# A change to a kernel

A Trainium2 kernel in raw Bass. Each change is traced through the code before it is run; then its result is given, and at the end why.

## The inputs

From the reference program:

~~~python
kernel_name = 'mk_flamingo_gated_d1_seqx_r4_4389c5'
~~~

The reference program's inputs, by name, type and shape:

~~~text
x: float32 [8, 256, 256]
ctx_1024: float32 [8, 256, 256]
mask_BxS2_bf1: bool [8, 256]
mask_BxSxS2_bf1: bool [8, 256, 256]
g_xattn: float32 [1]
g_ffn: float32 [1]
L0_xattn_Wq: float32 [256, 256]
L0_xattn_Wk: float32 [256, 256]
L0_xattn_Wv: float32 [256, 256]
L0_xattn_Wo: float32 [256, 256]
L0_xattn_bo: float32 [256]
L0_ffn_clip_x: float32 [1]
L0_ffn_clip_down: float32 [1]
L0_ffn_w_gate: float32 [704, 256]
L0_ffn_w_up: float32 [704, 256]
L0_ffn_w_down: float32 [256, 704]
~~~

## The kernel

This version passes the check below. Parts that the changes do not touch are left out, as marked.

~~~python
from contextlib import ExitStack
import concourse.bass as bass
from concourse import mybir
P = 128
ALU = mybir.AluOpType
ACT = mybir.ActivationFunctionType
AX = mybir.AxisListType
F32 = mybir.dt.float32
BF16 = mybir.dt.bfloat16
U8 = mybir.dt.uint8
MAGIC = 12582912.0
QMAX = 127.0
MASKED = 1e30
EPS = 1e-5
class Chain:
    def __init__(self, engine, sem):
        self.engine, self.sem, self.base, self.n = engine, sem, 0, 0
    def then(self, instruction):
        instruction.then_inc(self.sem, 1)
        self.n += 1
        return self.base + self.n
    def wait(self):
        self.engine.wait_ge(self.sem, self.base + self.n)
    def step(self, instruction):
        self.then(instruction)
        self.wait()
    def loop(self, i, per_iteration):
        self.before = self.base + self.n
        self.per = per_iteration
        self.base, self.n = self.before + i * per_iteration, 0
    def end(self, iterations):
        assert self.n == self.per, (self.n, self.per)
        self.base, self.n = self.before + iterations * self.per, 0
def flamingo_block(nc, x, ctx_in, mask_rows, mask_full, g_xattn, g_ffn, Wq, Wk, Wv, Wo, bo,
                   clip_x, clip_down, w_gate, w_up, w_down, out):
    B, S, E = x.shape
    I = w_gate.shape[0]
    H = 16
    D = E // H
    EC = E // P
    QC = S // P
    NT = B * QC
    T = B * S
    IC = -(-I // P)
    ILAST = I - (IC - 1) * P
    GROUPS = H // 4
    TERM_GROUPS = ((0, 3, 0), (3, 2, 1), (5, 1, 2))
    HI, MID, LO = (0, 2), (1, 1), (2, 0)
    KR = 6 * D
    KM = KR + 2
    HH = H // 2
    NCH = 4
    CW = T // NCH
    CT = CW // P
    PE_AT = {("pv", 3): H + 1, "max_tr": 1, ("back", 3): H + 3, ("pv", 0): 5, "att_tr": H + 5, "out": H + 7,
             ("pv", 1): 9, "next_max_tr": 9, ("back", 0): 11, ("pv", 2): 13, ("back", 1): 13, ("back", 2): H}
    DVE_AT = {("rec", 0): 12, ("div", 0): 13, ("rec", 1): 14, ("div", 1): 14, ("rec", 2): H, ("div", 2): H + 1,
              ("div", 3): H + 5, ("rec", 3): H + 4, "residual": H + 8, ("stats", 0): H + 10, ("stats", 1): H + 11,
              "means": H + 12, "row_max": H + 15}
    ACT_AT = {("ot", 3): H + 1, "max": 1, ("ot", 0): 7, "att": H + 5, ("ot", 1): 11, "next_max": 9, ("ot", 2): 13}
    POOL_CHUNKS, DVE_CHUNKS = (1, 4), (0, 2, 3, 5)
    SCALE = float(D) ** -0.5
    assert E == 2 * P and S == 2 * P and D == 16 and CW == 512
    scratch = nc.dram_tensor("qk_parts", (B, 2, 3, E, S), BF16).ap()
    x_dram = x.rearrange("b (c p) e -> p (b c) e", p=P)
    ctx_dram = ctx_in.rearrange("b (c p) e -> p (b c) e", p=P)
    out_dram = out.rearrange("b (c p) e -> p (b c) e", p=P)
    with ExitStack() as stack:
        def sb(name, shape, dt=F32):
            return stack.enter_context(nc.sbuf_tensor(name, shape, dt))
        def pb(name, shape, dt=F32):
            return stack.enter_context(nc.psum_tensor(name, shape, dt))
        def sem(name):
            return stack.enter_context(nc.semaphore(name))
        x_rows = sb("x_rows", [P, NT, E])
        w_t = sb("w_t", [P, 4, EC, E])
        v_all = sb("v_all", [P, NT, E])
        v_cur = sb("v_cur", [P, 2, QC, H, 2 * D])
        mask_u8 = sb("mask_u8", [P, NT, S], U8)
# ... lines 80 to 90 left out
        wd_scale = sb("wd_scale", [P, E])
        wd_diag = sb("wd_diag", [P, EC, P])
        neg_max = sb("neg_max", [P, 2, QC, H])
        max_f = sb("max_f", [HH, 2, S])
        max_parts = sb("max_parts", [HH, 2, 2, S], BF16)
        rec = sb("rec", [P, 2, QC, 4])
        stats1 = sb("stats1", [P, 2, QC, 6])
        mv1 = sb("mv1", [P, 2, QC, 2])
        rs1 = sb("rs1", [P, 2, QC])
        newton = sb("newton", [P, 3, QC])
        minus_half = sb("minus_half", [P, QC])
        stats2 = sb("stats2", [P, QC, 6])
        mv2_now = sb("mv2_now", [P, QC, 2])
        mv2 = sb("mv2", [P, NT, 2])
        rs2 = sb("rs2", [P, NT])
        row_max = sb("row_max", [P, NT])
        scal = sb("scal", [P, 24])
        mask_sum = sb("mask_sum", [P, NT])
        mask_all = sb("mask_all", [P, 1])
        full_rows = sb("full_rows", [P, 1], mybir.dt.int32)
        pad_u8 = sb("pad_u8", [NT, P], U8)
        pad_f = sb("pad_f", [NT, P])
        magic = sb("magic", [P, 1])
        minus_masked = sb("minus_masked", [P, 1])
        poison = sb("poison", [P, NT])
        gate_x = sb("gate_x", [P, NT])
        w_amax = sb("w_amax", [P, 2 * IC + EC])
        w_scale = sb("w_scale", [P, 2 * IC + EC])
        w_inv = sb("w_inv", [P, 2 * IC + EC])
        w_scale_x = sb("w_scale_x", [P, 2 * IC])
        h_max = sb("h_max", [P, NCH * IC])
        x_shift = sb("x_shift", [P, NT])
        big = sb("big", [P, IC * T])
        words = 2 * H * S // 2
        q_st = big[:, 0:words].bitcast(BF16).rearrange("p (a h s) -> p a h s", a=2, h=H)
        k_st = big[:, words:2 * words].bitcast(BF16).rearrange("p (a h s) -> p a h s", a=2, h=H)
        ctx_rows = big[:, 2 * words:2 * words + 2 * QC * E].rearrange("p (a c e) -> p a c e", a=2, c=QC)
        p_buf = big[:, 2 * words:2 * words + HH * QC * S].rearrange("p (h c s) -> p h c s", h=HH, c=QC)
        h_all = big[:, :].rearrange("p (c t) -> p c t", c=IC)
        arena = sb("arena", [P, 8192])
        used = [0]
        def part(size, first=False):
            used[0] = size if first else used[0] + size
            assert used[0] <= 8192
            return arena[:, used[0] - size:used[0]]
        w_rows = part(4 * EC * E, True).rearrange("p (w c e) -> p w c e", w=4, c=EC)
        xn = part(2 * QC * E).rearrange("p (a c e) -> p a c e", a=2, c=QC)
        xn_t = part(2 * EC * S).rearrange("p (a n) -> p a n", a=2)
        ctx_t = part(2 * EC * S).rearrange("p (a n) -> p a n", a=2)
        parts = part(2 * 2 * 3 * EC * S // 2).bitcast(BF16).rearrange("p (a w k n) -> p a w k n", a=2, w=2, k=3)
        resid = sb("resid", [P, 2, 2, EC * S])
        o_t = part(2 * S, True).rearrange("p (a s) -> p a s", a=2)
        att = part(2 * QC * E).rearrange("p (a c e) -> p a c e", a=2, c=QC)
        att_t = part(EC * S).rearrange("p (c s) -> p c s", c=EC)
        centred = part(QC * E).rearrange("p (c e) -> p c e", c=QC)
        xq = part(2 * CT * E, True).rearrange("p (a t e) -> p a t e", a=2, t=CT)
        xq_b = part(CT * E // 2).bitcast(BF16).rearrange("p (t e) -> p t e", t=CT)
        xq_t = part(EC * T // 2).bitcast(BF16).rearrange("p (c t) -> p c t", c=EC)
        silu = part(3 * CW).rearrange("p (a t) -> p a t", a=3)
        up_scaled = part(CW)
        h_round = wgu_rows[:].rearrange("p g c e -> p (g c e)").rearrange(
            "p (a c t) -> p a c t", a=CT, c=IC)
        hq = part(IC * T // 2, True).bitcast(BF16).rearrange("p (c t) -> p c t", c=IC)
        bank_a = pb("bank_a", [P, 2, 512])
        bank_b = pb("bank_b", [P, 4, 512])
        bank_o = pb("bank_o", [P, 512])
        bank_m = pb("bank_m", [P, 512])
        spare = (bank_o, bank_m)
        x_in = [sem(f"x_in{p}") for p in range(2)]
        c_in = [sem(f"c_in{p}") for p in range(2)]
        w_in = [sem(f"w_in{w}") for w in range(4)]
        ffn_w_in, mask_in, pad_in, small_in = sem("ffn_w_in"), sem("mask_in"), sem("pad_in"), sem("small_in")
        parts_out = [sem(f"parts_out{p}") for p in range(2)]
        stack_in = [[sem(f"stack_in{p}{h}") for h in range(2)] for p in range(2)]
        max_in = [sem(f"max_in{h}") for h in range(2)]
        stored = sem("stored")
        idents, consts, ones_rows = sem("idents"), sem("consts"), sem("ones_rows")
        w_tr, w_ready = sem("w_tr"), sem("w_ready")
        tanhs, tg_ready = sem("tanhs"), sem("tg_ready")
        mask_ready, pad_ready = sem("mask_ready"), sem("pad_ready")
        gate_ready, carrier = sem("gate_ready"), sem("carrier")
        all_ready, full_counted, full_ready = sem("all_ready"), sem("full_counted"), sem("full_ready")
        stats_done, rstd_done, xn_ready = sem("stats_done"), sem("rstd_done"), sem("xn_ready")
        xt_done, ct_done = sem("xt_done"), sem("ct_done")
        xn_t_ready, ctx_t_ready = sem("xn_t_ready"), sem("ctx_t_ready")
        q_done, k_done, v_done = sem("q_done"), sem("k_done"), sem("v_done")
        hi_done, mid_done, lo_done = sem("hi_done"), sem("mid_done"), sem("lo_done")
        res_done = sem("res_done")
        v_stored = sem("v_stored")
        w_scaled, w_rounded, w_whole = sem("w_scaled"), sem("w_rounded"), sem("w_whole")
        wq_tr, wq_ready = sem("wq_tr"), sem("wq_ready")
        diag_ready, diag_done, wd_scale_ready = sem("diag_ready"), sem("diag_done"), sem("wd_scale_ready")
        a_done, max_done = sem("a_done"), sem("max_done")
        mt_done, mf_done, mp_done = sem("mt_done"), sem("mf_done"), sem("mp_done")
        s_done, exp_done = sem("s_done"), sem("exp_done")
        v_ready = sem("v_ready")
        pv_done, ot_done = sem("pv_done"), sem("ot_done")
        ot_tr, nrm_done = sem("ot_tr"), sem("nrm_done")
        at_tr, at_done = sem("at_tr"), sem("at_done")
        wo_done, x_res_ready, x2_done = sem("wo_done"), sem("x_res_ready"), sem("x2_done")
        means_done, centre_done = sem("means_done"), sem("centre_done")
        row_done = sem("row_done")
        rs2_ready, amax_part, amax_spread, scale_ready = (
            sem("rs2_ready"), sem("amax_part"), sem("amax_spread"), sem("scale_ready"))
        poison_sum, x_over_scale = sem("poison_sum"), sem("x_over_scale")
        xq_ready, xq_tr, xq_t_ready = sem("xq_ready"), sem("xq_tr"), sem("xq_t_ready")
        pool_h_done, up_copied, pool_x = sem("pool_h_done"), sem("up_copied"), sem("pool_x")
        gate_done, up_done, silu_done, h_done = sem("gate_done"), sem("up_done"), sem("silu_done"), sem("h_done")
        pad_zero, h_scale_ready = sem("pad_zero"), sem("h_scale_ready")
        y_rounded, y_free, hq_ready = sem("y_rounded"), sem("y_free"), sem("hq_ready")
        down_done, y_scaled, out_ready = sem("down_done"), sem("y_scaled"), sem("out_ready")
        out_last = sem("out_last")
        dve_chain, pool_chain = sem("dve_chain"), sem("pool_chain")
        G, CLIP, TG, EXPC, SIG = (scal[:, n:n + 2] for n in (0, 2, 4, 6, 8))
        AMAX, S_X, INV_X, HMAX, S_H, INV_H, OUT_S, PSUM_, PALL, TMP, TMP2 = (scal[:, n:n + 1] for n in range(10, 21))
        block = stack.enter_context(nc.Block())
        def tiles(b):
            return slice(QC * b, QC * b + QC) if isinstance(b, int) else bass.ds(b * QC, QC)
        def tile(t):
            return slice(t, t + 1) if isinstance(t, int) else bass.ds(t, 1)
        def at_head(places, h, b, p, first=False, ahead=True):
            return [(what, b - 1, 1 - p) if at >= H else (what, b, p) for what, at in places.items()
                    if at == h + H and not first or at == h and (ahead or "next" not in what)]
        def leftover(places):
            return [what for what, at in sorted(places.items(), key=lambda x: x[1]) if at >= H]
        def w_load(queue, n, w):
            queue.dma_start(w_rows[:, n], w.rearrange("(c p) e -> p c e", p=P)).then_inc(w_in[n], 16)
        def ctx_load(queue, b):
            if b >= 2:
                queue.wait_ge(ct_done, b - 1)
            queue.dma_start(ctx_rows[:, b % 2], ctx_dram[:, tiles(b)]).then_inc(c_in[b % 2], 16)
        def product_free(n, c):
            if c in POOL_CHUNKS:
                return pool_h_done, 2 * n + (c // 3 + 1)
            return h_done, 4 * n + (DVE_CHUNKS.index(c) + 1)
        def alone(engine):
            engine.sem_inc(carrier, 1)
        def pairs(engine, first, last, step):
            with engine.Fori(0, (last - first + 1) // 2) as i:
                step(i * 2 + first, first % 2, i)
                step(i * 2 + (first + 1), 1 - first % 2, i)
        @block.sync
        def _(sp):
            def x_load(b):
                if b >= 2:
                    sp.wait_ge(x_in[b % 2], 16 * (b // 2))
                sp.dma_start(x_rows[:, tiles(b)], x_dram[:, tiles(b)]).then_inc(x_in[b % 2], 16)
            for p in range(2):
                sp.sem_inc(parts_out[p], 16)
            x_load(0)
            w_load(sp, 0, Wq)
            x_load(1)
            ctx_load(sp, 1)
            x_load(2)
            x_load(3)
            ctx_load(sp, 2)
            x_load(4)
            ctx_load(sp, 3)
            for n, v in enumerate((g_xattn, g_ffn, clip_x, clip_down)):
                sp.dma_start(scal[:, n:n + 1], v.partition_broadcast(P)).then_inc(small_in, 16)
            sp.dma_start(tg_bo[:], bo.partition_broadcast(P)).then_inc(small_in, 16)
            sp.dma_start(pad_u8[:], mask_rows.rearrange("b (c p) -> (b c) p", p=P)).then_inc(pad_in, 16)
            for g, w in enumerate((w_gate, w_up)):
                sp.dma_start(wgu_rows[:, g, 0:IC - 1],
                              w[0:(IC - 1) * P].rearrange("(c p) e -> p c e", p=P)).then_inc(ffn_w_in, 16)
                sp.dma_start(wgu_rows[0:ILAST, g, IC - 1], w[(IC - 1) * P:I]).then_inc(ffn_w_in, 16)
            sp.dma_start(wd_rows[:], w_down.rearrange("(c p) i -> p c i", p=P)).then_inc(ffn_w_in, 16)
            for b in range(5, B):
                x_load(b)
            w_load(sp, 3, Wo)
            def stack_load(b, p, half):
                h = slice(HH * half, HH * half + HH)
                parts_of = [scratch[tile(b), w].rearrange("a k (d h) s -> (a k d) h s", h=H) for w in range(2)]
                done = stack_in[p][half]
                for at, n, k in TERM_GROUPS:
                    sp.dma_start(q_st[at * D:(at + n) * D, p, h], parts_of[0][0:n * D, h]).then_inc(done, 16)
                    sp.dma_start(k_st[at * D:(at + n) * D, p, h], parts_of[1][k * D:(k + n) * D, h]
                                 ).then_inc(done, 16)
            def max_rows(b, p, half):
                sp.wait_ge(mp_done, 2 * b + half + 1)
                for k in range(2):
                    sp.dma_start(q_st[KR + k:KR + k + 1, p, HH * half:HH * half + HH],
                                 max_parts[:, half, k]).then_inc(max_in[half], 16)
            for b in range(B):
                if b == 6:
                    max_rows(0, 0, 0)
                sp.wait_ge(mid_done, 2 * b + 2)
                sp.wait_ge(lo_done, 2 * b + 2)
                sp.dma_start(scratch[b].rearrange("w k (c p) s -> p (w k c) s", p=P),
                             parts[:, b % 2].rearrange("p w k (c s) -> p (w k c) s", c=EC)
                             ).then_inc(parts_out[b % 2], 16)
                if b + 4 < B:
                    ctx_load(sp, b + 4)
                if 1 <= b <= 4:
                    first, half = divmod(b - 1, 2)
                    sp.wait_ge(parts_out[first], 32)
                    stack_load(first, first, half)
            for p in range(2):
                sp.wait_ge(parts_out[p], 16 + 16 * B // 2)
            def step(b, p, i=None, ahead=True, after=True):
                max_rows(b, p, 1)
                if after:
                    sp.wait_ge(s_done, H * b + HH)
                    stack_load(b + 2, p, 0)
                if ahead:
                    max_rows(b + 1, 1 - p, 0)
                if after:
                    sp.wait_ge(s_done, H * b + H)
                    stack_load(b + 2, p, 1)
            step(0, 0)
            step(1, 1)
            pairs(sp, 2, 5, step)
            step(6, 0, after=False)
            step(7, 1, ahead=False, after=False)
            with sp.Fori(0, B - 1) as b:
                sp.wait_ge(out_ready, b + 1)
                sp.dma_start(out_dram[:, tiles(b)], x_rows[:, tiles(b)]).then_inc(stored, 16)
            sp.wait_ge(out_last, 1)
            sp.dma_start(out_dram[:, tiles(B - 1)], x_rows[:, tiles(B - 1)]).then_inc(stored, 16)
            sp.wait_ge(stored, 16 * B)
        @block.gpsimd
        def _(pool):
            chain = Chain(pool, pool_chain)
            pool.memset(ident_f[:], 0.0).then_inc(idents, 1)
            pool.memset(ident_b[:], 0.0).then_inc(idents, 1)
            pool.wait_ge(idents, 2)
            for m in (ident_f, ident_b):
                pool.affine_select(out=m[:], in_=m[:], compare_op=ALU.not_equal, fill=1.0, base=0,
                                   pattern=[[-1, P]], channel_multiplier=1).then_inc(idents, 1)
            chain.step(pool.memset(minus_half[:], -0.5))
            pool.sem_inc(rs2_ready, 1)
            pool.memset(wd_t[ILAST:P, IC - 1], 0.0).then_inc(pad_zero, 1)
            pool.wait_ge(pad_zero, 1)
            def rstd(y, var, v, t, out):
                alone(pool)
                chain.step(pool.tensor_scalar(v, var, EPS, None, ALU.add))
                chain.step(pool.tensor_tensor(y, v, minus_half[:], ALU.pow))
                chain.step(pool.tensor_tensor(t, v, y, ALU.mult))
                chain.step(pool.tensor_tensor(v, t, y, ALU.mult))
                alone(pool)
                chain.step(pool.tensor_scalar(t, v, -0.5, 1.5, ALU.mult, ALU.add))
                alone(pool)
                return pool.tensor_tensor(out, y, t, ALU.mult)
            def project_rstd(b, p, i=None):
                pool.wait_ge(stats_done, b + 1)
                rstd(rs1[:, p], mv1[:, p, :, 1], newton[:, 0], newton[:, 1], rs1[:, p]).then_inc(rstd_done, 1)
            def lo_parts(b, p):
                for w in range(2):
                    pool.wait_ge(mid_done, 2 * b + w + 1)
                    pool.tensor_tensor(parts[:, p, w, LO[w]], resid[:, p, w], parts[:, p, w, MID[w]],
                                       ALU.subtract).then_inc(lo_done, 1)
            def project(b, p, i=None):
                project_rstd(b + 3, 1 - p)
                lo_parts(b, p)
            for b in range(3):
                project_rstd(b, b % 2)
            pool.wait_ge(rstd_done, 3)
            pool.memset(k_st[KR:KM].rearrange("r a h s -> r (a h s)").bitcast(mybir.dt.uint32), 0x3F803F80
                        ).then_inc(ones_rows, 1)
            pool.wait_ge(ones_rows, 1)
            with pool.Fori(0, 2) as i:
                chain.loop(i, 10)
                project(i * 2, 0)
                project(i * 2 + 1, 1)
            chain.end(2)
            def v_copy(b, p):
                alone(pool)
                pool.tensor_copy(v_cur[:, p, :, :, 0:D],
                                 v_all[:, tiles(b)].rearrange("p c (h d) -> p c h d", h=H)).then_inc(v_ready, 1)
            def max_split(b, half):
                pool.wait_ge(mf_done, 2 * b + half + 1)
                alone(pool)
                chain.step(pool.tensor_copy(max_parts[:, half, 0], max_f[:, half]))
                pool.tensor_tensor(max_parts[:, half, 1], max_f[:, half], max_parts[:, half, 0],
                                   ALU.subtract).then_inc(mp_done, 1)
            def second_norm(b, centre=True):
                pool.wait_ge(means_done, b + 1)
                alone(pool)
                if centre:
                    pool.tensor_tensor(centred[:], x_rows[:, tiles(b)],
                                       mv2_now[:, :, 0:1].to_broadcast([P, QC, E]), ALU.subtract
                                       ).then_inc(centre_done, 1)
                alone(pool)
                chain.step(pool.tensor_copy(mv2[:, tiles(b)], mv2_now[:]))
                rstd(newton[:, 2], mv2_now[:, :, 1], newton[:, 0], newton[:, 1], rs2[:, tiles(b)]).then_inc(rs2_ready, 1)
            def step(b, p, i=None, first=False, ahead=True):
                if not first:
                    pool.wait_ge(max_in[1], 32 * b)
                max_split(b, 1)
                pool.tensor_tensor(x_rows[:, tiles(b)], x_rows[:, tiles(b)],
                                   tg_bo[:].unsqueeze(1).to_broadcast([P, QC, E]), ALU.add
                                   ).then_inc(x_res_ready, 1)
                if ahead:
                    if not first:
                        pool.wait_ge(pv_done, GROUPS * b)
                    v_copy(b + 1, 1 - p)
                    pool.wait_ge(max_in[0], 32 * (b + 1))
                    max_split(b + 1, 0)
                if not first:
                    second_norm(b - 1)
            project(4, 0)
            lo_parts(5, 1)
            max_split(0, 0)
            lo_parts(6, 0)
            lo_parts(7, 1)
            pool.wait_ge(v_stored, B + 1)
            pool.wait_ge(consts, 1)
            v_copy(0, 0)
            pool.wait_ge(tg_ready, 1)
            step(0, 0, first=True)
            with pool.Fori(0, 3) as i:
                chain.loop(i, 16)
                step(i * 2 + 1, 1)
                step(i * 2 + 2, 0)
            chain.end(3)
            step(7, 1, ahead=False)
            second_norm(B - 1, centre=False)
            pool.wait_ge(rs2_ready, B + 1)
            pool.wait_ge(pv_done, GROUPS * B)
            pool.memset(h_all[ILAST:P, IC - 1], 0.0).then_inc(pad_zero, 1)
            pool.wait_ge(pad_zero, 2)
            def over_scale(n, tiles_of):
                for t in tiles_of:
                    i = n * CT + t
                    done = pool.tensor_scalar(xq[:, n % 2, t], x_rows[:, i], mv2[:, i, 0:1], rs2[:, i:i + 1],
                                              ALU.subtract, ALU.mult)
                done.then_inc(pool_x, 1)
            pool.wait_ge(scale_ready, 1)
            pool.wait_ge(xq_ready, 1)
            over_scale(2, (0, 1))
            over_scale(2, (2, 3))
            for n in range(NCH):
                for m, c in enumerate(POOL_CHUNKS):
                    pool.wait_ge(silu_done, n * IC + c + 4)
                    pool.wait_ge(up_copied, 2 * n + m + 1)
                    pool.tensor_tensor(h_all[:, c, n * CW:(n + 1) * CW], up_scaled[:], silu[:, 1], ALU.mult
                                       ).then_inc(pool_h_done, 1)
                    if n == 0:
                        pool.wait_ge(xq_ready, 2)
                        over_scale(3, (2 * m, 2 * m + 1))
            with pool.Fori(0, B - 1) as b:
                pool.wait_ge(y_scaled, b + 5)
                pool.tensor_tensor(x_rows[:, tiles(b)], x_rows[:, tiles(b)], v_all[:, tiles(b)], ALU.add
                                   ).then_inc(out_ready, 1)
        @block.scalar
        def _(act):
            ctx_load(act, 0)
            w_load(act, 1, Wk)
            w_load(act, 2, Wv)
            act.dma_start(mask_u8[:], mask_full.rearrange("b (c p) s -> p (b c) s", p=P)).then_inc(mask_in, 16)
            act.sem_inc(silu_done, 3)
            def weight_copy(n):
                act.wait_ge(w_tr, n + 1)
                src = spare[n % 2][:].rearrange("p (c f) -> p c f", c=EC)
                if n < 2:
                    for c in range(EC):
                        done = act.activation(w_t[:, n, c].rearrange("p (d h) -> p d h", d=D),
                                              src[:, c].rearrange("p (h d) -> p d h", d=D), ACT.Copy)
                else:
                    done = act.activation(w_t[:, n], src, ACT.Copy)
                done.then_inc(w_ready, 1)
            def xt_copy(b, p):
                act.wait_ge(xt_done, b + 1)
                act.activation(xn_t[:, p], bank_b[:, p], ACT.Copy).then_inc(xn_t_ready, 1)
            def project(b, p, j, ahead=True, pieces=(0, 0, 0)):
                for w, done in enumerate((q_done, k_done)):
                    act.wait_ge(done, b + 1)
                    if w == 0:
                        act.wait_ge(parts_out[p], 16 * j + 16)
                    act.activation(parts[:, p, w, HI[w]], bank_a[:, w], ACT.Copy).then_inc(hi_done, 1)
                    if w == 0:
                        round_weights(pieces[0], pieces[1])
                for w in range(2):
                    act.wait_ge(res_done, 2 * b + w + 3)
                    act.activation(parts[:, p, w, MID[w]], resid[:, p, w], ACT.Copy).then_inc(mid_done, 1)
                    if w == 0:
                        act.wait_ge(v_done, b + 1)
                        act.activation(v_all[:, tiles(b)], bank_o[:].rearrange("p (c e) -> p c e", c=QC), ACT.Copy
                                       ).then_inc(v_stored, 1)
                if ahead:
                    xt_copy(b + 2, p)
                round_weights(pieces[1], pieces[2])
            for n in range(2):
                weight_copy(n)
            xt_copy(0, 0)
            weight_copy(2)
            xt_copy(1, 1)
            act.wait_ge(consts, 3)
            def max_copy(b, half, start=False):
                act.wait_ge(mt_done, 2 * b + half + 1)
                if not start:
                    act.wait_ge(mp_done, 2 * b + half - 1)
                act.activation(max_f[:, half], bank_m[0:HH, 0:S], ACT.Copy).then_inc(mf_done, 1)
            weight_pieces = [(wgu_rows[0:r, g, c], g * IC + c, r) for g in range(2) for c in range(IC)
                             for r in [P if c < IC - 1 else ILAST]]
            weight_pieces += [(wd_rows[:, c], 2 * IC + c, P) for c in range(EC)]
            def round_weights(first, last):
                if last > first:
                    act.wait_ge(w_scaled, 1)
                for rows, n, r in weight_pieces[first:last]:
                    act.activation(rows, rows, ACT.Identity, scale=w_inv[0:r, n:n + 1], bias=magic[0:r]
                                   ).then_inc(w_rounded, 1)
            def mask_biases(b):
                act.wait_ge(mask_in, 16)
                t = bass.ds(b * (2 * QC), 2 * QC)
                act.activation(mask_bias[:, t], mask_u8[:, t], ACT.Identity, scale=MASKED, bias=minus_masked[:]
                               ).then_inc(mask_ready, 1)
            def project_and_mask(b, p, j):
                project(b, p, j)
                mask_biases(b)
            pairs(act, 0, 3, project_and_mask)
            act.wait_ge(small_in, 80)
            act.activation(TG, G, ACT.Tanh).then_inc(tanhs, 1)
            act.activation(EXPC, CLIP, ACT.Exp, scale=-1.0).then_inc(tanhs, 1)
            weight_copy(3)
            project(4, 0, 2)
            act.wait_ge(ffn_w_in, 80)
            project(5, 1, 2, pieces=(0, 3, 5))
            max_copy(0, 0, True)
            project(6, 0, 3, ahead=False, pieces=(5, 8, 10))
            project(7, 1, 3, ahead=False, pieces=(10, 12, 14))
            def exp(b, h, start):
                act.wait_ge(s_done, H * b + h + 1)
                if not (start and h < HH):
                    act.wait_ge(pv_done, GROUPS * b + h // 4 - 1)
                act.activation(p_buf[:, h % HH], bank_a[:, h % 2].rearrange("p (c s) -> p c s", c=QC), ACT.Exp,
                               scale=SCALE).then_inc(exp_done, 1)
            def ot_copy(b, g, start=False):
                act.wait_ge(pv_done, GROUPS * b + g + 1)
                if not start:
                    act.wait_ge(ot_tr, GROUPS * b + g - 1)
                act.activation(o_t[:, g % 2], bank_o[:, 0:S], ACT.Copy).then_inc(ot_done, 1)
            def att_copy(b):
                act.wait_ge(at_tr, b + 1)
                act.activation(att_t[:], bank_m[:].rearrange("p (c s) -> p c s", c=EC), ACT.Copy
                               ).then_inc(at_done, 1)
            def ffn_weights(n):
                act.wait_ge(wq_tr, n + 1)
                bank = bank_b[:, n % 2].bitcast(BF16)
                if n < 6:
                    g, c = n // 3, 2 * (n % 3)
                    w = min(2 * P, I - c * P)
                    act.activation(wgu_t[:, g, :, c * P:c * P + w],
                                   bank[:, 0:2 * EC * P].rearrange("p (k f) -> p k f", k=EC)[:, :, 0:w],
                                   ACT.Copy).then_inc(wq_ready, 1)
                elif n < 9:
                    c = 2 * (n - 6)
                    w = 2 if n < 8 else 1
                    act.activation(wd_t[:, c:c + w], bank[:, 0:w * E].rearrange("p (c e) -> p c e", c=w),
                                   ACT.Copy).then_inc(wq_ready, 1)
                else:
                    act.activation(wd_t[0:ILAST, IC - 1], bank[0:ILAST, 0:E], ACT.Copy).then_inc(wq_ready, 1)
            def other(what, b, start=False):
                if what == "max":
                    max_copy(b, 1, start)
                elif what == "next_max":
                    max_copy(b + 1, 0)
                elif what == "att":
                    att_copy(b)
                else:
                    ot_copy(b, what[1], start and what[1] < 2)
            def step(b, p, i=None, first=False, ahead=True):
                for h in range(H):
                    exp(b, h, first)
                    for what, of, _ in at_head(ACT_AT, h, b, p, first, ahead):
                        other(what, of, first)
                    if not ahead and h >= HH:
                        ffn_weights(h - HH)
# ... lines 559 to 566 left out
            act.activation(scal[:, 21:22], magic[:], ACT.Silu)
            act.wait_ge(scale_ready, 1)
            def xq_copy(n):
                act.wait_ge(xq_tr, n + 1)
                act.activation(xq_t[:, :, bass.ds(n * CW, CW)],
                               bank_m[:].bitcast(BF16).rearrange("p (k t) -> p k t", k=EC), ACT.Copy
                               ).then_inc(xq_t_ready, 1)
# ... lines 574 to 587 left out
            for t in range(CT):
                done = act.activation(xq[:, 1, t], x_rows[:, CT + t], ACT.Identity, scale=rs2[:, CT + t:CT + t + 1],
                                      bias=x_shift[:, CT + t:CT + t + 1])
            done.then_inc(x_over_scale, 1)
            xq_copy(0)
            with act.Fori(0, NCH - 1) as n:
                silus(n)
            silus(3, copy=False)
            act.wait_ge(h_scale_ready, 1)
            with act.Fori(0, NCH) as n:
                for q in range(CT):
                    t = n * CT + q
# ... lines 600 to 603 left out
        def _(dve):
# ... lines 605 to 608 left out
            dve.memset(ones_f[:], 1.0).then_inc(consts, 1)
            for s, n in ((res_done, 2), (v_stored, 1), (h_done, 2), (pool_h_done, 1), (y_free, CT), (y_scaled, 4)):
                dve.sem_inc(s, n)
            def stats(b, p, j):
                dve.wait_ge(x_in[p], j * 16 + 16)
                alone(dve)
                for c in range(QC):
                    chain.then(dve.bn_stats(stats1[:, p, c], x_rows[:, tile(b * QC + c)]))
                chain.wait()
                alone(dve)
                for c in range(QC):
                    done = dve.bn_aggr(mv1[:, p, c], stats1[:, p, c])
                done.then_inc(stats_done, 1)
            def normalise(b, p):
                dve.wait_ge(rstd_done, b + 1)
                for c in range(QC):
                    done = dve.tensor_scalar(xn[:, p, c], x_rows[:, tile(b * QC + c)].squeeze(1),
                                             mv1[:, p, c, 0:1], rs1[:, p, c:c + 1], ALU.subtract, ALU.mult)
                done.then_inc(xn_ready, 1)
            def ctx_copy(b, p):
                dve.wait_ge(ct_done, b + 1)
                dve.tensor_copy(ctx_t[:, p], bank_b[:, 2 + p]).then_inc(ctx_t_ready, 1)
            def maxima(b, p, h, bank):
                dve.wait_ge(a_done, H * b + h + 1)
                dve.tensor_reduce(neg_max[:, p, :, h], bank.rearrange("p (c s) -> p c s", c=QC),
                                  axis=AX.X, op=ALU.max, negate=True).then_inc(max_done, 1)
# ... lines 635 to 651 left out
            def mask_sums(n):
                dve.wait_ge(mask_in, 16)
                t = bass.ds(n * (NT // 4), NT // 4)
                chain.then(dve.tensor_reduce(mask_sum[:, t], mask_u8[:, t], axis=AX.X, op=ALU.add))
            def weight_amax(g):
                dve.wait_ge(ffn_w_in, 80)
                chain.then(dve.tensor_reduce(w_amax[:, bass.ds(g * IC, IC - 1)], wgu_rows[:, tile(g), 0:IC - 1].squeeze(1),
                                             axis=AX.X, op=ALU.max, apply_absolute_value=True))
                chain.then(dve.tensor_reduce(w_amax[0:ILAST, bass.ds(g * IC + (IC - 1), 1)],
                                             wgu_rows[0:ILAST, tile(g), IC - 1].squeeze(1),
                                             axis=AX.X, op=ALU.max, apply_absolute_value=True))
# ... lines 663 to 670 left out
            ctx_copy(1, 1)
            with dve.Fori(0, 2) as i:
                chain.loop(i, 8)
                project(i * 2, 0, i)
# ... lines 675 to 689 left out
            dve.tensor_scalar(tg_bo[:], tg_bo[:], TG[:, 0:1], None, ALU.mult).then_inc(tg_ready, 1)
            chain.step(dve.tensor_scalar(EXPC, EXPC, 1.0, None, ALU.add))
            chain.then(dve.reciprocal(SIG, EXPC))
            dve.wait_ge(full_counted, 1)
            chain.step(dve.tensor_tensor(poison[:], mask_sum[:], bank_o[:, 0:NT], ALU.min))
            chain.step(dve.reciprocal(poison[:], poison[:]))
            chain.step(dve.tensor_scalar(poison[:], poison[:], 0.0, None, ALU.mult))
            dve.tensor_reduce(PSUM_, poison[:], axis=AX.X, op=ALU.add).then_inc(poison_sum, 1)
            dve.tensor_scalar(gate_x[:], poison[:], TG[:, 0:1], None, ALU.add).then_inc(gate_ready, 1)
            dve.tensor_copy(full_rows[:], bank_o[:, NT:NT + 1]).then_inc(full_ready, 1)
            project(6, 0, 3, xs=False, st=False, heads=range(8, 12))
            project(7, 1, 3, xs=False, st=False, heads=range(12, 16))
            rows = bank_m[:, 0:QC * P].rearrange("p (c h x) -> p c h x", c=QC, h=4)
            def reciprocals(b, g):
                dve.wait_ge(ot_tr, GROUPS * b + g + 1)
                chain.then(dve.reciprocal(rec[:, g % 2], rows[:, :, :, D]))
            def divide(b, p, g):
                chain.wait()
                dve.tensor_tensor(att[:, p, :, 4 * D * g:4 * D * (g + 1)].rearrange("p c (h d) -> p c h d", h=4),
                                  rows[:, :, :, 0:D],
                                  rec[:, g % 2].unsqueeze(3).to_broadcast([P, QC, 4, D]), ALU.mult
                                  ).then_inc(nrm_done, 1)
            def residual(b):
                dve.wait_ge(x_res_ready, b + 1)
                dve.wait_ge(wo_done, b + 1)
                for c in range(QC):
                    t = tile(b * QC + c)
                    done = dve.scalar_tensor_tensor(x_rows[:, t].squeeze(1), bank_m[:, c * E:(c + 1) * E],
                                                    gate_x[:, t], x_rows[:, t].squeeze(1), ALU.mult, ALU.add)
                done.then_inc(x2_done, 1)
            def row_stats(b, c):
                dve.wait_ge(x2_done, b + 1)
                alone(dve)
                chain.then(dve.bn_stats(stats2[:, c], x_rows[:, tile(b * QC + c)]))
            def row_means(b):
                chain.wait()
                dve.wait_ge(rs2_ready, b + 1)
                alone(dve)
                for c in range(QC):
                    done = dve.bn_aggr(mv2_now[:, c], stats2[:, c])
                done.then_inc(means_done, 1)
            def row_maxima(b):
                if isinstance(b, int) and b == B - 1:
                    dve.wait_ge(means_done, B)
                    for c in range(QC):
                        done = dve.tensor_scalar(centred[:, c], x_rows[:, b * QC + c], mv2_now[:, c, 0:1], None,
                                                 ALU.subtract)
                    done.then_inc(centre_done, 1)
                dve.wait_ge(centre_done, b + 1)
                dve.tensor_reduce(row_max[:, tiles(b)], centred[:], axis=AX.X, op=ALU.max, apply_absolute_value=True
                                  ).then_inc(row_done, 1)
            def whole_weights(u):
                ranges = ((wgu_b[:, :, 0:IC - 1], wgu_rows[:, :, 0:IC - 1]),
                          (wgu_b[0:ILAST, :, IC - 1], wgu_rows[0:ILAST, :, IC - 1]), (wd_b[:], wd_rows[:]))
                if u == 0:
                    dve.wait_ge(w_rounded, 2 * IC + EC)
                    for whole, rounded in ranges:
                        chain.then(dve.tensor_scalar(whole, rounded, -MAGIC, None, ALU.add))
                if u == 2:
                    chain.wait()
# ... lines 750 to 770 left out
            def step(b, p, first=False, ahead=True):
                for h in range(H):
                    for what, of, q in at_head(DVE_AT, h, b, p, first):
                        other(what, of, q)
                    if ahead:
                        maxima(b + 1, 1 - p, h, bank_b[:, h % 4])
                    elif h % 2:
                        whole_weights(h // 2)
            step(0, 0, first=True)
            with dve.Fori(0, 3) as i:
                chain.loop(i, 12)
                step(i * 2 + 1, 1)
# ... lines 783 to 787 left out
            dve.wait_ge(diag_done, 1)
            chain.step(dve.tensor_reduce(PALL, bank_o[:, E:E + P], axis=AX.X, op=ALU.add))
            chain.then(dve.tensor_tensor(SIG[:, 0:1], SIG[:, 0:1], PALL, ALU.add))
            dve.tensor_copy(wd_scale[:], bank_o[:, 0:E]).then_inc(wd_scale_ready, 1)
            dve.wait_ge(rs2_ready, B + 1)
# ... lines 793 to 795 left out
            def quant_scale(amax, sigmoid, scale, inverse):
                chain.step(dve.tensor_scalar(scale, amax, sigmoid, 1.0 / QMAX, ALU.mult, ALU.mult))
                chain.step(dve.reciprocal(inverse, scale))
# ... lines 799 to 801 left out
            chain.step(dve.tensor_scalar(rs2[:], rs2[:], INV_X, None, ALU.mult))
            dve.scalar_tensor_tensor(x_shift[:], mv2[:, :, 0], -1.0, rs2[:], ALU.mult, ALU.mult).then_inc(scale_ready, 1)
            def quantise(n, a):
                dve.wait_ge(xq_tr, n)
                if isinstance(n, int):
                    dve.wait_ge(x_over_scale, 1)
                else:
                    dve.wait_ge(pool_x, n * 2 - 2)
                chain.then(dve.tensor_scalar(xq_b[:], xq[:, tile(a)].squeeze(1), MAGIC, MAGIC, ALU.add, ALU.subtract))
            def clip():
                chain.wait()
                dve.tensor_scalar(xq_b[:], xq_b[:], QMAX, -QMAX - 1, ALU.min, ALU.max).then_inc(xq_ready, 1)
            for t in range(CT):
                chain.then(dve.tensor_scalar(xq[:, 0, t], x_rows[:, t], mv2[:, t, 0:1], rs2[:, t:t + 1],
                                             ALU.subtract, ALU.mult))
            chain.wait()
            chain.then(dve.tensor_scalar(xq_b[:], xq[:, 0], MAGIC, MAGIC, ALU.add, ALU.subtract))
            chain.then(dve.tensor_scalar(w_scale_x[:], w_scale[:, 0:2 * IC], S_X, None, ALU.mult))
            clip()
# ... lines 821 to 824 left out
            def h_maximum(n, c):
                r, u = (P if c < IC - 1 else ILAST), n * IC + c
                if c in POOL_CHUNKS:
                    dve.wait_ge(pool_h_done, 2 * n + c // 3 + 2)
                else:
                    dve.wait_ge(h_done, 4 * n + DVE_CHUNKS.index(c) + 3)
                chain.then(dve.tensor_reduce(h_max[0:r, tile(u)], h_all[0:r, c, bass.ds(n * CW, CW)], axis=AX.X, op=ALU.max,
                                             apply_absolute_value=True))
            def products(n, ahead=False):
# ... lines 834 to 847 left out
                h_maximum(n, 4)
            with dve.Fori(0, 2) as n:
                chain.loop(n, IC + 1)
                products(n, ahead=True)
# ... lines 852 to 862 left out
            def whole(b):
                def round_tile(i):
                    dve.wait_ge(y_rounded, i + 1)
                    dve.tensor_scalar(hq[:, :, i * P:(i + 1) * P], h_round[:, i % CT], -MAGIC, None, ALU.add
                                      ).then_inc(y_free, 1)
                def clip_tile(i):
                    t = slice(i * P, (i + 1) * P)
                    dve.wait_ge(y_free, i + CT + 1)
                    dve.tensor_scalar(hq[:, :, t], hq[:, :, t], QMAX, -QMAX - 1, ALU.min, ALU.max
                                      ).then_inc(hq_ready, 1)
# ... lines 873 to 880 left out
            def scale_down(b):
                if b == 0:
                    chain.wait()
                dve.wait_ge(down_done, b + 1)
                dve.tensor_tensor(v_all[:, tiles(b)], bank_b[:, b % 4].rearrange("p (c e) -> p c e", c=QC),
                                  wd_scale[:].unsqueeze(1).to_broadcast([P, QC, E]), ALU.mult
                                  ).then_inc(y_scaled, 1)
            for b in range(B):
                whole(b)
# ... lines 890 to 892 left out
            scale_down(B - 1)
            dve.wait_ge(y_scaled, B + 4)
            dve.tensor_tensor(x_rows[:, tiles(B - 1)], x_rows[:, tiles(B - 1)], v_all[:, tiles(B - 1)], ALU.add
                              ).then_inc(out_last, 1)
        @block.tensor
        def _(pe):
            mm, tr = nc.tensor.matmul, nc.tensor.transpose
            pe.wait_ge(idents, 4)
            def weight_tr(n):
                pe.wait_ge(w_in[n], 16)
                for k in range(EC):
                    for f in range(EC):
                        done = tr(spare[n % 2][:, k * E + f * P:k * E + (f + 1) * P],
                                  w_rows[:, n, f, k * P:(k + 1) * P], ident_f[:])
                done.then_inc(w_tr, 1)
# ... lines 908 to 920 left out
            def max_tr(b, p, half, used):
                pe.wait_ge(*used)
                pe.wait_ge(max_done, H * b + HH * (half + 1))
                for c in range(QC):
                    done = tr(bank_m[0:HH, c * P:(c + 1) * P], neg_max[:, p, c, HH * half:HH * (half + 1)],
                              ident_f[:])
                done.then_inc(mt_done, 1)
                return mf_done, 2 * b + half + 1
# ... lines 929 to 975 left out
            pe.wait_ge(w_ready, 3)
            with pe.Fori(0, 2) as i:
                project(i * 2, 0, i)
                project(i * 2 + 1, 1, i)
# ... lines 980 to 1014 left out
            def attend(masked):
                def scores_for_max(b, p, j, h):
                    if h % HH == 0:
                        pe.wait_ge(stack_in[p][h // HH], 96 * j + 96)
                    pe.wait_ge(max_done, H * b + h - 3)
                    for c in range(QC):
                        to = bank_b[:, h % 4, c * S:(c + 1) * S]
                        done = mm(to, q_st[0:KR, p, h, c * P:(c + 1) * P], k_st[0:KR, p, h], start=True,
                                  stop=not masked)
                        if masked:
                            done = mm(to, ident_b[:], mask_bias[:, tile(b * QC + c)].squeeze(1), start=False, stop=True)
                    done.then_inc(a_done, 1)
# ... lines 1027 to 1040 left out
                def product_with_v(b, p, g, start=False):
                    if g == 0:
                        pe.wait_ge(v_ready, b + 1)
                    pe.wait_ge(exp_done, H * b + 4 * g + 4)
                    if not start:
                        pe.wait_ge(ot_done, GROUPS * b + g)
                    for k in range(QC):
                        for n in range(4):
                            h = 4 * g + n
                            done = mm(bank_o[n * 2 * D:(n + 1) * 2 * D, 0:S], v_cur[:, p, k, h],
                                      p_buf[:, h % HH, k], start=(k == 0), stop=(k == QC - 1))
                    done.then_inc(pv_done, 1)
                def back_tr(b, g, used):
                    pe.wait_ge(*used)
                    pe.wait_ge(ot_done, GROUPS * b + g + 1)
                    for c in range(QC):
                        done = tr(bank_m[:, c * P:(c + 1) * P], o_t[:, g % 2, c * P:(c + 1) * P], ident_f[:])
                    done.then_inc(ot_tr, 1)
                    return nrm_done, GROUPS * b + g + 1
                def att_tr(b, p, used):
                    pe.wait_ge(*used)
                    for f in range(EC):
                        for c in range(QC):
                            done = tr(bank_m[:, f * S + c * P:f * S + (c + 1) * P],
                                      att[:, p, c, f * P:(f + 1) * P], ident_f[:])
                    done.then_inc(at_tr, 1)
                    return at_done, b + 1
                def project_out(b, used):
                    pe.wait_ge(*used)
                    pe.wait_ge(at_done, b + 1)
                    for c in range(QC):
                        for f in range(EC):
                            done = mm(bank_m[:, c * E:(c + 1) * E], att_t[:, f, c * P:(c + 1) * P], w_t[:, 3, f],
                                      start=(f == 0), stop=(f == EC - 1))
                    done.then_inc(wo_done, 1)
                    return x2_done, b + 1
                def other(what, b, p, used, start=False):
                    if what == "max_tr":
# ... lines 1079 to 1089 left out
                def step(b, p, j, used, first=False, ahead=True):
                    for h in range(H):
                        scores_for_exp(b, p, h, first)
                        if ahead:
                            scores_for_max(b + 1, 1 - p, j + p, h)
                        for what, of, q in at_head(PE_AT, h, b, p, first, ahead):
                            used = other(what, of, q, used, first)
                        if not ahead and h >= H // 2:
                            ffn_weights(h - H // 2)
                    return used
                def last_used(b):
                    at, what = max((at, what) for what, at in PE_AT.items() if what[0] == "back" and at < H)
                    return nrm_done, GROUPS * (b - 1) + what[1] + 1
                pe.wait_ge(res_done, 2 * B + 2)
                pe.wait_ge(v_stored, B + 1)
                used = step(0, 0, 0, (mf_done, 1), first=True)
                with pe.Fori(0, 3) as i:
                    b = i * 2 + 1
                    used = step(b, 1, i, last_used(b))
# ... lines 1109 to 1117 left out
            full = pe.value_load(full_rows[0:1, 0:1], min_val=0, max_val=P * S)
            with pe.If(full == P * S):
                used = attend(False)
            with pe.Else():
                attend(True)
            pe.wait_ge(*used)
            def spread(to, column):
                return tr(to, column.to_broadcast([P, P]), ident_f[:])
# ... lines 1126 to 1133 left out
            def xq_transpose(n):
                pe.wait_ge(xq_ready, n + 1)
                bank = bank_m[:].bitcast(BF16)
                for k in range(EC):
                    for t in range(CT):
                        done = tr(bank[:, k * CW + t * P:k * CW + (t + 1) * P], xq_b[:, t, k * P:(k + 1) * P],
                                  ident_b[:])
                done.then_inc(xq_tr, 1)
            xq_transpose(0)
            up_banks = (bank_b[:, 3], bank_a[:, 0], bank_a[:, 1])
            def gate_up(n, ahead=True):
                pe.wait_ge(xq_t_ready, n + 1)
                for c in range(IC):
# ... lines 1147 to 1156 left out
                    if ahead and c == 2:
                        xq_transpose(n + 1)
            with pe.Fori(0, NCH - 1) as n:
                gate_up(n)
            gate_up(NCH - 1, ahead=False)
            pe.wait_ge(amax_part, 2)
            spread(bank_m[:, 0:P], TMP2).then_inc(amax_spread, 1)
            def down(n, p, i=None):
                for q in range(2):
                    b = n * 2 + q
                    pe.wait_ge(y_scaled, b + 1)
                    for c in range(QC):
                        pe.wait_ge(hq_ready, b * QC + c + 1)
                        for f in range(IC):
                            last = mm(bank_b[:, 2 * p + q, c * E:(c + 1) * E],
                                      hq[:, f, bass.ds(b * S + c * P, P)], wd_t[:, f],
                                      start=(f == 0), stop=(f == IC - 1))
                    last.then_inc(down_done, 1)
            pe.wait_ge(pad_zero, 2)
            pairs(pe, 0, 3, down)
_INS = ['x', 'ctx_1024', 'mask_BxS2_bf1', 'mask_BxSxS2_bf1', 'g_xattn', 'g_ffn', 'L0_xattn_Wq', 'L0_xattn_Wk',
        'L0_xattn_Wv', 'L0_xattn_Wo', 'L0_xattn_bo', 'L0_ffn_clip_x', 'L0_ffn_clip_down', 'L0_ffn_w_gate',
        'L0_ffn_w_up', 'L0_ffn_w_down']
def kernel(**inputs):
    import numpy as _np
    import concourse.bacc as _bacc
    from concourse import mybir as _mybir
    from concourse.bass_utils import run_bass_kernel_spmd as _run
    nc = _bacc.Bacc("TRN2", target_bir_lowering=False, num_devices=1)
    arrays, args = {}, []
    for name in _INS:
# ... lines 1188 to 1191 left out
        args.append(nc.dram_tensor(f"in_{name}", a.shape, _mybir.dt.from_np(a.dtype), kind="ExternalInput").ap())
    shape = inputs['x'].shape
    out = nc.dram_tensor("out_0", shape, _mybir.dt.float32, kind="ExternalOutput").ap()
# ... lines 1195 to 1198 left out
~~~

## The check

Each version is built for the chip and then run in the instruction-level simulator with its race detector on. The run must end, and the outputs must be finite and agree with the reference within bounds. A version can fail by a data race, a semaphore race, a deadlock, NaN or inf, wrong values, a read of memory that it has not written, or a refusal by the build. The simulator fills memory that was never written with NaN and refuses most reads of bytes that still belong to an earlier tile.

## Change 1, to the kernel above

~~~diff
--- before.py
+++ after.py
@@ -198,8 +198,8 @@
         gate_done, up_done, silu_done, h_done = sem("gate_done"), sem("up_done"), sem("silu_done"), sem("h_done")
         pad_zero, h_scale_ready = sem("pad_zero"), sem("h_scale_ready")
         y_rounded, y_free, hq_ready = sem("y_rounded"), sem("y_free"), sem("hq_ready")
-        down_done, y_scaled, out_ready = sem("down_done"), sem("y_scaled"), sem("out_ready")
-        out_last = sem("out_last")
+        down_done, y_scaled, x2_stored = sem("down_done"), sem("y_scaled"), sem("x2_stored")
+        out_last, summed = sem("out_last"), sem("summed")
         dve_chain, pool_chain = sem("dve_chain"), sem("pool_chain")
         G, CLIP, TG, EXPC, SIG = (scal[:, n:n + 2] for n in (0, 2, 4, 6, 8))
         AMAX, S_X, INV_X, HMAX, S_H, INV_H, OUT_S, PSUM_, PALL, TMP, TMP2 = (scal[:, n:n + 1] for n in range(10, 21))
@@ -302,12 +302,14 @@
             pairs(sp, 2, 5, step)
             step(6, 0, after=False)
             step(7, 1, ahead=False, after=False)
-            with sp.Fori(0, B - 1) as b:
-                sp.wait_ge(out_ready, b + 1)
-                sp.dma_start(out_dram[:, tiles(b)], x_rows[:, tiles(b)]).then_inc(stored, 16)
+            sp.wait_ge(scale_ready, 1)
+            for b in range(B - 1):
+                sp.wait_ge(x2_done, b + 1)
+                sp.dma_start(out_dram[:, tiles(b)], x_rows[:, tiles(b)]).then_inc(x2_stored, 16)
             sp.wait_ge(out_last, 1)
             sp.dma_start(out_dram[:, tiles(B - 1)], x_rows[:, tiles(B - 1)]).then_inc(stored, 16)
-            sp.wait_ge(stored, 16 * B)
+            sp.wait_ge(stored, 16)
+            sp.wait_ge(summed, 16 * (B - 1))
         @block.gpsimd
         def _(pool):
             chain = Chain(pool, pool_chain)
@@ -428,10 +430,10 @@
                     if n == 0:
                         pool.wait_ge(xq_ready, 2)
                         over_scale(3, (2 * m, 2 * m + 1))
-            with pool.Fori(0, B - 1) as b:
+            pool.wait_ge(x2_stored, 16 * (B - 1))
+            for b in range(B - 1):
                 pool.wait_ge(y_scaled, b + 5)
-                pool.tensor_tensor(x_rows[:, tiles(b)], x_rows[:, tiles(b)], v_all[:, tiles(b)], ALU.add
-                                   ).then_inc(out_ready, 1)
+                pool.dma_start(out_dram[:, tiles(b)], v_all[:, tiles(b)], accum_op=ALU.add).then_inc(summed, 16)
         @block.scalar
         def _(act):
             ctx_load(act, 0)
~~~

### Trace

1. The diff, hunk by hunk.
 - Semaphores: `out_ready` goes; `x2_stored` and `summed` arrive.
 - SP tail: the `Fori` waiting on `out_ready` becomes an unrolled loop that waits on `scale_ready` once, then on `x2_done`, and stores `x_rows` tiles 0 to B-2 with increments to `x2_stored`. The closing wait becomes `stored` 16 plus `summed` 16*(B-1).
 - Pool tail: the `tensor_tensor` add into `x_rows` becomes a wait on `x2_stored`, then accumulating DMAs from `v_all` into `out_dram`, counted by `summed`.

2. Names and semaphore count. `out_ready` had one producer (the removed Pool add) and one waiter (the removed SP loop); no other printed line uses it. The printed declarations number about 105 semaphores before the change and one more after it, under the 256 on the core, of which some are reserved. The left-out lines cannot be checked for the name.

3. Sizes. The kernel's own calls, `step(7, 1, ahead=False)` with `second_norm(B - 1, ...)`, imply B = 8, so QC = 2 and NT = 16. The unrolled loops take b = 0..6 on both queues. Neither tail touches a `Chain`, so removing the Pool `Fori` unbalances no `chain.loop`/`chain.end` pair.

4. Does each new store read finished bytes? For b = 0, SP waits `x2_done` 1; for b = 3, 4; for b = 6, 7. `residual(b)` issues QC = 2 `scalar_tensor_tensor` writes to `x_rows`, and only the last carries `then_inc(x2_done, 1)`. The question is whether c = 0 is covered. Both are VectorE instructions in a strict FIFO queue, and `row_stats` for the tile runs only after `x2_done`. Its result feeds the means and Pool's rstd before `scale_ready`, which SP has also awaited. DVE adds nothing to `x2_done` in its initial `sem_inc` list, so value b+1 belongs to tile b. The RAW edge on `x_rows` is closed.

5. Is `x_rows[:, tiles(b)]` written after `residual(b)` while SP reads it? The Pool bias add `x_rows + tg_bo` precedes it through `x_res_ready`. Pool `second_norm` and `over_scale`, ACT's `xq[:, 1, t]` and DVE's `xq[:, 0, t]` only read the tile. The removed Pool add was the later writer for tiles 0 to 6. The remaining late writer is the DVE add on tiles(B - 1), columns 14 and 15, while the new stores cover columns 0 to 13. No overlap is found.

6. The final tile. SP waits `out_last` 1, which the DVE add increments after `wait_ge(y_scaled, B + 4)`, then stores tile 7 with `stored`. `stored` now receives one DMA, so it ends at 16 and `wait_ge(stored, 16)` is the full count.

7. The DRAM dependency: an accumulate reads and rewrites out tile b, which the plain store wrote from another queue. The Trainium skill warns that accumulating DMAs hold nothing between read and write, and that queue placement gives no order. Pool therefore needs the store's completion. It waits `x2_stored` at 16*(B-1) = 112, and seven stores give exactly 7*16 = 112. Several in-flight DMAs share this semaphore, and a partial threshold could be met by a mixture of engine increments. At 112, however, every increment of every store is needed, so all seven have landed. No intermediate value is awaited anywhere.

8. Do the accumulates clash with each other or with the final store? `out_dram[:, tiles(b)]` is batch b of `out`, rows b*256 to b*256+255. Batches 0 to 6 each receive one accumulate, and batch 7 receives only the plain store. Each DMA names an element once: p, c and e map to distinct addresses. Batches may be in flight together without sharing bytes, and a destination never read before being stored removes the unwritten-memory concern.

9. The source `v_all`. `scale_down(b)` writes `v_all[:, tiles(b)]` and increments `y_scaled`, which DVE started at 4. Pool awaits 5 for b = 0, 8 for b = 3 and 11 for b = 6; these are 4 + (b+1), so `scale_down(b)` is complete. Later `scale_down` calls touch other tiles. The old V contents were written by ACT and copied by Pool `v_copy` much earlier on Pool's own stream. No printed line rewrites tile b during the DMA.

10. Legality. `pool.dma_start(..., accum_op=ALU.add)` is issued from GpSimd, and the Trainium skill makes per-element accumulate an SWDGE feature. Source and destination are both fp32, both have 128 partitions by 2 by 256 elements, and neither is PSUM. Runs are 256 floats, or 1 KiB, giving 256 runs per DMA and 1792 over seven, moderate for the descriptor carveout. The SBUF side steps partitions only in its leading dimension.

11. Can the new waits cycle? SP reaches `scale_ready` after `max_rows(7, 1, 1)`, whose producers need no store. DVE produces `scale_ready` from the norm statistics, with no dependence on `x2_stored`. Pool reaches its `x2_stored` wait after its last product; the new stores need only `x2_done` and `scale_ready`, both earlier. DVE's `scale_down` needs `down_done`, and PE's `down` needs `y_scaled`, never `summed`. The left-out parts of `whole` cannot be read, but the old Pool tail signalled only `out_ready`. No cycle appears.

12. Are the removed waits missed, and does the run finish with the data in place? The old loop ordered SP after Pool's sum; now the sum itself goes to DRAM. SP ends on `summed` 112, which is 7*16, so every accumulate must land before it leaves. Arithmetic is fp32 x2 plus fp32 y, the same sum as before. `scale_ready` is incremented once by one instruction, so several waiters can read it without an ambiguous count.

13. Weighing. No certain fault emerges. The riskiest access is the read-modify-write of `out_dram[:, tiles(b)]` beside SP's store, closed by `pool.wait_ge(x2_stored, 16 * (B - 1))`. The remaining uncertainty is in left-out lines and in how the builder treats Pool's accumulating DMA. The forecast is a pass.

Verdict before the run: it passes the check (chance of passing: 85 in 100).

### Result

The version passed the check. It also gave the right result on a Trainium2 chip.

## Why change 1 passed

A near version failed with a semaphore race:

~~~text
SemaphoreRace: SP (I-363) increments semaphore 120:stored from 112 to 128 and is not ordered after Pool (I-5755)'s wait for it >= 112, which can be met by Pool (I-852) (incremented it to 16), Pool (I-854) (incremented it to 32), Pool (I-856) (incremented it to 48), Pool (I-858) (incremented it to 64), Pool (I-860) (incremented it to 80), Pool (I-862) (incremented it to 96), Pool (I-864) (incremented it to 112) and also by Pool (I-854) (incremented it to 32), Pool (I-856) (incremented it to 48), Pool (I-858) (incremented it to 64), Pool (I-860) (incremented it to 80), Pool (I-862) (incremented it to 96), Pool (I-864) (incremented it to 112) and this update: on hardware the wait may pass after [cut]
~~~

From that version to this one:

~~~diff
--- before.py
+++ after.py
@@ -200,5 +200,5 @@
         y_rounded, y_free, hq_ready = sem("y_rounded"), sem("y_free"), sem("hq_ready")
         down_done, y_scaled, x2_stored = sem("down_done"), sem("y_scaled"), sem("x2_stored")
-        out_last = sem("out_last")
+        out_last, summed = sem("out_last"), sem("summed")
         dve_chain, pool_chain = sem("dve_chain"), sem("pool_chain")
         G, CLIP, TG, EXPC, SIG = (scal[:, n:n + 2] for n in (0, 2, 4, 6, 8))
@@ -309,5 +309,6 @@
             sp.wait_ge(out_last, 1)
             sp.dma_start(out_dram[:, tiles(B - 1)], x_rows[:, tiles(B - 1)]).then_inc(stored, 16)
-            sp.wait_ge(stored, 16 * B)
+            sp.wait_ge(stored, 16)
+            sp.wait_ge(summed, 16 * (B - 1))
         @block.gpsimd
         def _(pool):
@@ -433,5 +434,5 @@
             for b in range(B - 1):
                 pool.wait_ge(y_scaled, b + 5)
-                pool.dma_start(out_dram[:, tiles(b)], v_all[:, tiles(b)], accum_op=ALU.add).then_inc(stored, 16)
+                pool.dma_start(out_dram[:, tiles(b)], v_all[:, tiles(b)], accum_op=ALU.add).then_inc(summed, 16)
         @block.scalar
         def _(act):
~~~

The place most easily broken is the DRAM read-modify-write: SP stores x2 into `out_dram[:, tiles(b)]`, then Pool accumulates onto the same bytes. A DMA skill page says an accumulate holds nothing between its read and its write and that sharing a queue does not order a read or a write after an earlier write. `pool.wait_ge(x2_stored, 16 * (B - 1))` closes it: seven stores give exactly 112, so every increment is needed.

The second place is the completion count. In the near version Pool's seven accumulates and SP's last store all incremented `stored`. The message says Pool's wait for 112 (I-5755) can be met by all seven Pool updates, I-852 to I-864, or by I-854 to I-864 plus SP's I-363, six plus one, leaving I-852 out. I-363 is ordered neither after that wait nor after all seven Pool updates. The printed Pool code has no wait on `stored`, so I-5755 is likely added by the builder.

The deciding rule comes from the message: one wait must not be satisfiable by different sets of unordered increments. A DMA skill page agrees for DMAs sharing a semaphore. Here `.then_inc(summed, 16)` leaves `summed` to Pool alone and `stored` to SP alone, so 112 of `summed` has one meaning and `sp.wait_ge(stored, 16)` another. The near version on a chip: not run.

The trace in hindsight. The forecast was right. Step 7 decided the memory side: 7*16 = 112 needs every store. Steps 6 and 12 recounted `stored` as 16 and `summed` as 112, which is where the split keeps the kernel right, but no step asked what two issuers on one semaphore would do, so the near version's hazard was met only through its counts. The semaphore recount gives 105 before and 106 after. Step 11 rested partly on left-out lines, of `whole` and before `scale_ready`; the simulator and chip passes settle that no hang arose in those runs. The doubt in step 13 about Pool's accumulating DMA is settled too: the build accepted it.

To carry over. When a change moves a DMA to another issuing engine, check whether its completion semaphore is also incremented by another engine's unordered DMA, and whether some wait value can be met by different sets of those increments.
